# Weight preparation and the layer-norm prologue spread over the first steps of the hand-synchronised pipeline, with a new PSUM bank for one transposed weight

A Trainium2 kernel in raw Bass, reviewed for correctness before it was run.

## The reference

~~~python
import numpy as np
import jax
import jax.numpy as jnp
def _softmax(x, axis=-1):
    return jax.nn.softmax(x, axis=axis)
def _gelu(x):
    return jax.nn.gelu(x, approximate=True)
def _silu(x):
    return jax.nn.silu(x)
def _sigmoid(x):
    return jax.nn.sigmoid(x)
def _layernorm(x, axis=-1, eps=1e-05):
    m = jnp.mean(x, axis=axis, keepdims=True)
    v = jnp.var(x, axis=axis, keepdims=True)
    return (x - m) / jnp.sqrt(v + eps)
def _scatter_add(tgt, idx, src, axis=0):
    return tgt.at[idx].add(src)
def _segment_sum(src, seg, n):
    return jax.ops.segment_sum(src, seg, n)
kernel_name = 'mk_xattn_ffn_d1_seqx_r4_955910'
def setup_inputs(seed: int=0):
    np.random.seed(seed)
    _w = jnp.asarray
    def _rec_inputs():
        import jax
        import jax.numpy as jnp
        _rk = jax.random.key(seed)
        x = -0.000125 + 0.9999 * jax.random.normal(jax.random.fold_in(_rk, 1), (32, 256, 256), jnp.float32)
        _lenS = 256 - jax.random.randint(jax.random.fold_in(_rk, 7), (32,), 0, max(1, 256 // 4) + 1, jnp.int32)
        _lenS2 = 77 - jax.random.randint(jax.random.fold_in(_rk, 8), (32,), 0, max(1, 77 // 4) + 1, jnp.int32)
        _ctx_1024P = jax.random.normal(jax.random.fold_in(_rk, 11), (32, 16, 256), jnp.float32)
        _ctx_1024c = jax.random.dirichlet(jax.random.fold_in(_rk, 511), 0.3 * jnp.ones((16,), jnp.float32), (32, 77))
        _ctx_1024t = jnp.einsum('bsk,bkd->bsd', _ctx_1024c, _ctx_1024P)
        _ctx_1024t = _ctx_1024t * jax.lax.rsqrt(jnp.mean(jnp.square(_ctx_1024t)) + 1e-12) * 0.953939
        ctx_1024 = -1.39393e-06 + 0.999914 * (_ctx_1024t + 0.3 * jax.random.normal(jax.random.fold_in(_rk, 611), (32, 77, 256), jnp.float32))
        _validS = jnp.arange(256)[None, :] < _lenS[:, None]
        _validS2 = jnp.arange(77)[None, :] < _lenS2[:, None]
        _causal = jnp.tril(jnp.ones((256, 256), dtype=bool))
        mask_BxS2_bf0 = jnp.logical_not(jnp.ones((32, 77), dtype=bool))
        return (x, ctx_1024, mask_BxS2_bf0)
    x, ctx_1024, mask_BxS2_bf0 = _rec_inputs()
    def _L0_xattn_setup():
        import jax, jax.numpy as jnp
        import numpy as np
        B, LX, LY, D = (32, 256, 128, 256)
        key = jax.random.key(seed)
        k1, k2, k3, k4 = jax.random.split(key, 4)
        x = jax.random.normal(k1, (B, LX, D), dtype=jnp.float32)
        y = jax.random.normal(k2, (B, LY, D), dtype=jnp.float32)
        y_mask = jnp.zeros((B, LY), dtype=bool)
        W = jax.random.normal(k3, (D, D), dtype=jnp.float32) * (1.0 / np.sqrt(D))
        b = jax.random.normal(k4, (D,), dtype=jnp.float32) * 0.01
        return {'x': x, 'y': y, 'y_mask': y_mask, 'W': W, 'b': b}
    _L0_xattn_all = _L0_xattn_setup()
    _L0_xattn_in = {k: v for k, v in _L0_xattn_all.items() if k in ('W', 'b')}
    del _L0_xattn_all
    def _L0_ffn_setup():
        import jax, jax.numpy as jnp
        import numpy as np
        DIM = 256
        def _reference_tuple_inner(x, W_r, W_k, W_v, mu_r, mu_k):
            B, T, C = x.shape
            x_prev = jnp.concatenate([jnp.zeros((B, 1, C), x.dtype), x[:, :-1, :]], axis=1)
            xr = mu_r * x + (1.0 - mu_r) * x_prev
            xk = mu_k * x + (1.0 - mu_k) * x_prev
            r = jax.nn.sigmoid(jnp.einsum('btc,dc->btd', xr, W_r))
            k = jnp.einsum('btc,dc->btd', xk, W_k)
            k_act = jnp.square(jax.nn.relu(k))
            out = r * jnp.einsum('btc,dc->btd', k_act, W_v)
            new_state = x[:, -1, :]
            return (out, new_state)
        key = jax.random.key(seed)
        ks = jax.random.split(key, 6)
        B, T, C = (8, 512, DIM)
        x = jax.random.normal(ks[0], (B, T, C), dtype=jnp.float32)
        s = 1.0 / np.sqrt(C)
        W_r = jax.random.uniform(ks[1], (C, C), jnp.float32, -s, s)
        W_k = jax.random.uniform(ks[2], (C, C), jnp.float32, -s, s)
        W_v = jax.random.uniform(ks[3], (C, C), jnp.float32, -s, s)
        mu_r = jax.random.uniform(ks[4], (C,), jnp.float32)
        mu_k = jax.random.uniform(ks[5], (C,), jnp.float32)
        return {'x': x, 'W_r': W_r, 'W_k': W_k, 'W_v': W_v, 'mu_r': mu_r, 'mu_k': mu_k}
    _L0_ffn_all = _L0_ffn_setup()
    _L0_ffn_in = {k: v for k, v in _L0_ffn_all.items() if k in ('W_r', 'W_k', 'W_v', 'mu_r', 'mu_k')}
    del _L0_ffn_all
    return {'x': x, 'ctx_1024': ctx_1024, 'mask_BxS2_bf0': mask_BxS2_bf0, 'L0_xattn_W': _L0_xattn_in['W'], 'L0_xattn_b': _L0_xattn_in['b'], 'L0_ffn_W_r': _L0_ffn_in['W_r'], 'L0_ffn_W_k': _L0_ffn_in['W_k'], 'L0_ffn_W_v': _L0_ffn_in['W_v'], 'L0_ffn_mu_r': _L0_ffn_in['mu_r'], 'L0_ffn_mu_k': _L0_ffn_in['mu_k']}
def reference(x, ctx_1024, mask_BxS2_bf0, L0_xattn_W, L0_xattn_b, L0_ffn_W_r, L0_ffn_W_k, L0_ffn_W_v, L0_ffn_mu_r, L0_ffn_mu_k):
    import jax
    import jax.numpy as jnp
    def _L0_xattn_ref(x, y, y_mask, W, b):
        import jax, jax.numpy as jnp
        import numpy as np
        B, LX, LY, D = (32, 256, 128, 256)
        x_proj = jax.nn.relu(jnp.einsum('bxd,ed->bxe', x, W) + b)
        y_proj = jax.nn.relu(jnp.einsum('byd,ed->bye', y, W) + b)
        scores = jnp.einsum('bxd,byd->bxy', x_proj, y_proj)
        scores = jnp.where(y_mask[:, None, :], -jnp.inf, scores)
        att = jax.nn.softmax(scores, axis=-1)
        return jnp.einsum('bxy,byd->bxd', att, y)
    def _L0_ffn_ref(x, W_r, W_k, W_v, mu_r, mu_k):
        import jax, jax.numpy as jnp
        import numpy as np
        DIM = 256
        def _reference_tuple_inner(x, W_r, W_k, W_v, mu_r, mu_k):
            B, T, C = x.shape
            x_prev = jnp.concatenate([jnp.zeros((B, 1, C), x.dtype), x[:, :-1, :]], axis=1)
            xr = mu_r * x + (1.0 - mu_r) * x_prev
            xk = mu_k * x + (1.0 - mu_k) * x_prev
            r = jax.nn.sigmoid(jnp.einsum('btc,dc->btd', xr, W_r))
            k = jnp.einsum('btc,dc->btd', xk, W_k)
            k_act = jnp.square(jax.nn.relu(k))
            out = r * jnp.einsum('btc,dc->btd', k_act, W_v)
            new_state = x[:, -1, :]
            return (out, new_state)
        return _reference_tuple_inner(x, W_r, W_k, W_v, mu_r, mu_k)[0]
    x = x + _L0_xattn_ref(_layernorm(x, axis=-1), ctx_1024, mask_BxS2_bf0, L0_xattn_W, L0_xattn_b)
    x = x + _L0_ffn_ref(_layernorm(x, axis=-1), L0_ffn_W_r, L0_ffn_W_k, L0_ffn_W_v, L0_ffn_mu_r, L0_ffn_mu_k)
    return x
_drawn_inputs = setup_inputs
def setup_inputs(seed=0):
    import zlib
    import numpy as np
    out = dict(_drawn_inputs(seed))
    spreads = {}
    factors = {'L0_xattn_b': 3.457, 'L0_ffn_W_r': 4.042, 'L0_ffn_mu_r': 8.0}
    for name, (base, spread) in spreads.items():
        noise = np.random.default_rng([zlib.crc32(name.encode()), seed]).standard_normal(out[name].shape)
        drawn = base * np.exp(spread * noise) if base else spread * noise
        out[name] = jnp.asarray(drawn.astype(out[name].dtype))
    for name, factor in factors.items():
        out[name] = (out[name] * factor).astype(out[name].dtype)
    return out
~~~

## The kernel before

This version passed the check below.

~~~python
import concourse.bass as bass
from concourse import mybir
from contextlib import ExitStack
def xattn_rwkv_ffn_kernel(nc, x, ctx, mask, W, b, W_r, W_k, W_v, mu_r, mu_k, out):
    f32, f32r, u8 = mybir.dt.float32, mybir.dt.float32r, mybir.dt.uint8
    ALU, ACT, AX = mybir.AluOpType, mybir.ActivationFunctionType, mybir.AxisListType
    B, L, D = x.shape
    K = ctx.shape[1]
    P = 128
    PAIRS = B // 2
    T = 2 * L // P
    TB = L // P
    N = 2 * L
    C = D // P
    KP = 2 * K
    EPS = 1e-5
    FIRST, LAST = -2, PAIRS + 1
    LOOP = (4, PAIRS - 2)
    x_rows = x.rearrange("b (t p) d -> p (b t) d", p=P)
    out_rows = out.rearrange("b (t p) d -> p (b t) d", p=P)
    ctx_rows = ctx.rearrange("b k d -> k b d")
    es = ExitStack()
    with es:
        def sb(name, shape, dt=f32):
            return es.enter_context(nc.sbuf_tensor(name, shape, dt))
        def sem(name):
            return es.enter_context(nc.semaphore(name))
        def ring(name, shape, dt=f32):
            return [sb(f"{name}{i}", shape, dt) for i in range(2)]
        ident = sb("ident", [P, P])
        wT_hi = sb("wT_hi", [P, 4, C, D], f32r)
        wT_lo = sb("wT_lo", [P, 4, C, D], f32r)
        XP, WR, WK, WV = range(4)
        wT_xp = sb("wT_xp", [P, C, D])
        bias_col = sb("bias_col", [P, C])
        mu = sb("mu", [P, 2, C])
        one_minus_mu = sb("one_minus_mu", [P, 2, C])
        neg_half = sb("neg_half", [P, 2 * T])
        mask_u8 = sb("mask_u8", [P, B * K], u8)
        mask_bias = sb("mask_bias", [P, B, K])
        X = sb("X", [P, B * TB, D])
        xn = sb("xn", [P, T, D])
        bn1 = sb("bn1", [P, T, 6])
        mv = sb("mv", [P, 2 * T, 2])
        ve = sb("ve", [P, 2 * T])
        rstd = sb("rstd", [P, 2 * T])
        nm2 = sb("nm2", [P, T])
        xnT_hi = sb("xnT_hi", [P, C, N], f32r)
        xnT_lo = sb("xnT_lo", [P, C, N], f32r)
        y = ring("y", [K, 2, D])
        yT = sb("yT", [P, C, KP])
        xp = sb("xp", [P, C, N])
        yp = sb("yp", [P, C, KP])
        sc = sb("sc", [P, T, K])
        nmx = sb("nmx", [P, T])
        prob = sb("prob", [P, T, K])
        psums = sb("psums", [P, T])
        rinv = sb("rinv", [P, T])
        probT = sb("probT", [K, N])
        x1_both = sb("x1", [P, 2, T, D])
        x1 = [x1_both[:, i, :, :] for i in range(2)]
        w_rows = x1_both[:, :, :, :].rearrange("p i (m c) d -> p (i m) c d", c=C)
        bn2 = sb("bn2", [P, T, 6])
        xn2 = sb("xn2", [P, T, D])
        z = sb("z", [P, C, 2, L + 1])
        mur_z = sb("mur_z", [P, C, N])
        muk_z = sb("muk_z", [P, C, N])
        mixr = sb("mixr", [P, C, N])
        mixr_hi = sb("mixr_hi", [P, C, N], f32r)
        mixr_lo = sb("mixr_lo", [P, C, N], f32r)
        mixk = sb("mixk", [P, C, N])
        mixk_hi = sb("mixk_hi", [P, C, N], f32r)
        mixk_lo = sb("mixk_lo", [P, C, N], f32r)
        kact = sb("kact", [P, C, N])
        kact_hi = sb("kact_hi", [P, C, N], f32r)
        kact_lo = sb("kact_lo", [P, C, N], f32r)
        th = sb("th", [P, T, D])
        g = sb("g", [P, T, D])
        swap = [es.enter_context(nc.psum_tensor(f"swap{i}", [P, 2, 512], f32)) for i in range(2)]
        fixed = es.enter_context(nc.psum_tensor("fixed", [P, 2, 512], f32))
        key_bank = es.enter_context(nc.psum_tensor("key_bank", [P, 512], f32))
        score_bank = es.enter_context(nc.psum_tensor("score_bank", [P, 512], f32))
        def rows(bank2):
            return bank2[:, :, :].rearrange("p c (t d) -> p (c t) d", d=D)
        w_banks = [swap[0][:, 0, :], swap[1][:, 0, :], swap[1][:, 1, :], key_bank[:, :]]
        w_loaded = [sem(f"w_loaded{m}") for m in range(4)]
        small_loaded = sem("small_loaded")
        x_loaded = [sem("x_loaded0"), sem("x_loaded1")]
        y_loaded = [sem("y_loaded0"), sem("y_loaded1")]
        stored = sem("stored")
        ident_ready, pool_const = sem("ident_ready"), sem("pool_const")
        wT_done, wT_hi_ready, wT_lo_ready = sem("wT_done"), sem("wT_hi_ready"), sem("wT_lo_ready")
        dve_const, table_loaded = sem("dve_const"), sem("table_loaded")
        xnT_done, yT_done = sem("xnT_done"), sem("yT_done")
        xp_done, yp_done = sem("xp_done"), sem("yp_done")
        score_done, probT_done, attn_done = sem("score_done"), sem("probT_done"), sem("attn_done")
        zT_done, k_done, r_done, kv_done = sem("zT_done"), sem("k_done"), sem("r_done"), sem("kv_done")
        xnT_hi_ready, yT_ready = sem("xnT_hi_ready"), sem("yT_ready")
        xp_ready, yp_ready = sem("xp_ready"), sem("yp_ready")
        krelu_ready, kact_ready, kact_hi_ready = sem("krelu_ready"), sem("kact_ready"), sem("kact_hi_ready")
        z_ready, muk_z_ready, mur_z_ready = sem("z_ready"), sem("muk_z_ready"), sem("mur_z_ready")
        mixr_hi_ready = sem("mixr_hi_ready")
        prob_ready, th_ready, probT_ready = sem("prob_ready"), sem("th_ready"), sem("probT_ready")
        x1_ready, bn2_ready, mv2_ready = sem("x1_ready"), sem("bn2_ready"), sem("mv2_ready")
        bn1_ready, mv1_ready, xn_ready = sem("bn1_ready"), sem("mv1_ready"), sem("xn_ready")
        sc_ready, nmx_ready, rinv_ready = sem("sc_ready"), sem("nmx_ready"), sem("rinv_ready")
        mixr_ready, mixr_lo_ready = sem("mixr_ready"), sem("mixr_lo_ready")
        mixk_ready, mixk_hi_ready = sem("mixk_ready"), sem("mixk_hi_ready")
        g_ready = sem("g_ready")
        xnT_lo_ready = sem("xnT_lo_ready")
        ve_ready, rstd_ready = sem("ve_ready"), sem("rstd_ready")
        nm2_ready, xn2_ready = sem("nm2_ready"), sem("xn2_ready")
        kact_lo_ready, mixk_lo_ready, res_ready = sem("kact_lo_ready"), sem("mixk_lo_ready"), sem("res_ready")
        def live(p):
            return not isinstance(p, int) or 0 <= p < PAIRS
        def some(p):
            return not isinstance(p, int) or p >= 0
        def steps(eng, step, weights=None, at=0):
            for u in range(FIRST, LOOP[0]):
                if u == at and weights:
                    weights()
                step(u, u % 2)
            with eng.Fori(LOOP[0] // 2, LOOP[1] // 2) as i:
                for s in range(2):
                    step(2 * i + s, s)
            for u in range(LOOP[1], LAST + 1):
                step(u, u % 2)
        block = es.enter_context(nc.Block())
        @block.sync
        def _(sp):
            def load_x(p, par):
                if some(p - 2):
                    sp.wait_ge(x_loaded[par], 8 * (p - par))
                sp.dma_start(X[:, bass.ds(T * p, T), :], x_rows[:, bass.ds(T * p, T), :]).then_inc(x_loaded[par], 16)
            def load_y(p, par):
                if some(p - 2):
                    sp.wait_ge(attn_done, 2 * (p - 2) + 2)
                sp.dma_start(y[par][:, :, :], ctx_rows[:, bass.ds(2 * p, 2), :]).then_inc(y_loaded[par], 16)
            def step(u, s):
                if live(u + 2):
                    load_x(u + 2, s)
                if live(u + 1):
                    load_y(u + 1, 1 - s)
                if live(u - 2):
                    sp.wait_ge(res_ready, 2 * (u - 2) + 2)
                    sp.dma_start(out_rows[:, bass.ds(T * (u - 2), T), :], g[:, :, :]).then_inc(stored, 16)
            def smalls():
                with nc.allow_non_contiguous_dma(reason="three vectors of one value a partition"):
                    sp.dma_start(bias_col[:, :], b.rearrange("(c p) -> p c", p=P)).then_inc(small_loaded, 16)
                    for i, m in enumerate((mu_r, mu_k)):
                        sp.dma_start(mu[:, i, :], m.rearrange("(c p) -> p c", p=P)).then_inc(small_loaded, 16)
            steps(sp, step, smalls)
            sp.wait_ge(stored, 16 * PAIRS)
        @block.gpsimd
        def _(pool):
            pool.memset(ident[:, :], 0.0).then_inc(ident_ready, 1)
            pool.memset(neg_half[:, :], -0.5).then_inc(pool_const, 1)
            pool.wait_ge(ident_ready, 1)
            pool.affine_select(out=ident[:, :], in_=ident[:, :], compare_op=ALU.not_equal, fill=1.0,
                               base=0, pattern=[[-1, P]], channel_multiplier=1).then_inc(ident_ready, 1)
            pool.memset(z[:, :, :, 0:1], 0.0).then_inc(pool_const, 1)
            pool.wait_ge(pool_const, 2)
            def step(u, s):
                p = u - 2
                if live(p):
                    pool.wait_ge(mixr_hi_ready, p + 1)
                    if some(p - 1):
                        pool.wait_ge(r_done, 2 * p)
                    pool.tensor_tensor(mixr_lo[:, :, :], mixr[:, :, :], mixr_hi[:, :, :].bitcast(f32),
                                       ALU.subtract).then_inc(mixr_lo_ready, 1)
                if live(u + 1) or live(u - 1):
                    if live(u + 1):
                        pool.wait_ge(mv1_ready, u + 2)
                    if live(u - 1):
                        pool.wait_ge(mv2_ready, u)
                    a, z_ = (0 if live(u - 1) else T), (2 * T if live(u + 1) else T)
                    if some(u - 1):
                        pool.wait_ge(xn_ready, u + 1 if live(u) else PAIRS)
                    pool.nop(nofuse=True)
                    pool.tensor_scalar(ve[:, a:z_], mv[:, a:z_, 1], EPS, None, ALU.add).then_inc(ve_ready, 1)
                    if live(u - 1):
                        pool.tensor_scalar(nm2[:, :], mv[:, 0:T, 0], -1.0, None, ALU.mult).then_inc(nm2_ready, 1)
                    pool.wait_ge(ve_ready, u + 2)
                    pool.tensor_tensor(rstd[:, a:z_], ve[:, a:z_], neg_half[:, a:z_], ALU.pow).then_inc(rstd_ready, 1)
                p = u - 1
                if live(p):
                    pool.wait_ge(nm2_ready, p + 1)
                    pool.wait_ge(rstd_ready, u + 2)
                    if some(p - 1):
                        pool.wait_ge(zT_done, 2 * p)
                    pool.nop(nofuse=True)
                    for t in range(T):
                        i = pool.tensor_scalar(xn2[:, t, :], x1[1 - s][:, t, :], nm2[:, t:t + 1],
                                               rstd[:, t:t + 1], ALU.add, ALU.mult)
                    i.then_inc(xn2_ready, 1)
                p = u - 1
                if live(p):
                    pool.wait_ge(mixk_hi_ready, p + 1)
                    if some(p - 1):
                        pool.wait_ge(k_done, C * p)
                    pool.tensor_tensor(mixk_lo[:, :, :], mixk[:, :, :], mixk_hi[:, :, :].bitcast(f32),
                                       ALU.subtract).then_inc(mixk_lo_ready, 1)
            steps(pool, step)
        @block.scalar
        def _(act):
            for m, w in enumerate((W, W_r, W_k, W_v)):
                act.dma_start(w_rows[:, m, :, :], w.rearrange("(c p) d -> p c d", p=P)).then_inc(w_loaded[m], 16)
            act.dma_start(mask_u8[:, :], mask.rearrange("b k -> (b k)").partition_broadcast(P)).then_inc(small_loaded, 16)
            act.wait_ge(pool_const, 1)
            act.activation(sc[:, 0, 0:2 * T], neg_half[:, :], ACT.Copy).then_inc(table_loaded, 1)
            def weights():
                act.wait_ge(wT_done, 1)
                act.activation(wT_xp[:, :, :], w_banks[XP], ACT.Copy).then_inc(wT_hi_ready, 1)
                for m in range(4):
                    act.wait_ge(wT_done, m + 1)
                    act.activation(wT_hi[:, m, :, :], w_banks[m], ACT.Copy,
                                   scale=0.5 if m == WV else 1.0).then_inc(wT_hi_ready, 1)
            def step(u, s):
                p = u - 2
                if live(p):
                    act.wait_ge(mixr_ready, p + 1)
                    if some(p - 1):
                        act.wait_ge(r_done, 2 * p)
                    act.activation(mixr_hi[:, :, :], mixr[:, :, :], ACT.Copy).then_inc(mixr_hi_ready, 1)
                p = u
                if live(p):
                    if some(p - 1):
                        act.wait_ge(score_done, p)
                    if isinstance(u, int) and u == 0:
                        act.wait_ge(small_loaded, 64)
                    for c in range(C):
                        act.wait_ge(xp_done, C * p + c + 1)
                        act.activation(xp[:, c, :], swap[s][:, c, :], ACT.Relu,
                                       bias=bias_col[:, c:c + 1]).then_inc(xp_ready, 1)
                    act.wait_ge(yp_done, p + 1)
                    for c in range(C):
                        act.activation(yp[:, c, :], key_bank[:, c * KP:(c + 1) * KP], ACT.Relu,
                                       bias=bias_col[:, c:c + 1]).then_inc(yp_ready, 1)
                p = u - 2
                if live(p):
                    if some(p - 1):
                        act.wait_ge(kact_lo_ready, p)
                    for c in range(C):
                        act.wait_ge(k_done, C * p + c + 1)
                        act.activation(kact[:, c, :], swap[1 - s][:, c, :], ACT.Relu).then_inc(krelu_ready, 1)
                    act.wait_ge(krelu_ready, C * p + C)
                    act.activation(kact[:, :, :], kact[:, :, :], ACT.Square).then_inc(kact_ready, 1)
                    act.wait_ge(kact_ready, p + 1)
                    if some(p - 1):
                        act.wait_ge(kv_done, 2 * p)
                    act.activation(kact_hi[:, :, :], kact[:, :, :], ACT.Copy).then_inc(kact_hi_ready, 1)
                p = u
                if live(p):
                    act.wait_ge(nmx_ready, p + 1)
                    if some(p - 1):
                        act.wait_ge(probT_done, p)
                    for t in range(T):
                        i = act.activation(prob[:, t, :], sc[:, t, :], ACT.Exp, bias=nmx[:, t:t + 1],
                                           accum_out=psums[:, t:t + 1])
                    i.then_inc(prob_ready, 1)
                p = u - 2
                if live(p):
                    if some(p - 1):
                        act.wait_ge(g_ready, 2 * p)
                    for h in range(2):
                        act.wait_ge(r_done, 2 * p + h + 1)
                        act.activation(th[:, 2 * h:2 * h + 2, :], rows(fixed)[:, 2 * h:2 * h + 2, :], ACT.Tanh,
                                       scale=0.5).then_inc(th_ready, 1)
                for h in range(2):
                    p = u - 1
                    if live(p):
                        if h == 0 and some(p - 1):
                            act.wait_ge(mixk_ready, p)
                            act.wait_ge(mixr_ready, p)
                        act.wait_ge(zT_done, C * p + h + 1)
                        act.activation(z[:, h, :, 1:L + 1], swap[s][:, h, :].rearrange("p (b l) -> p b l", b=2),
                                       ACT.Copy).then_inc(z_ready, 1)
                        act.activation(muk_z[:, h, :], swap[s][:, h, :], ACT.Copy,
                                       scale=mu[:, 1, h:h + 1]).then_inc(muk_z_ready, 1)
                p = u
                if live(p):
                    act.wait_ge(probT_done, p + 1)
                    if some(p - 1):
                        act.wait_ge(attn_done, 2 * p)
                    act.activation(probT[:, :], key_bank[0:K, 0:N], ACT.Copy).then_inc(probT_ready, 1)
                p = u + 1
                if live(p):
                    if some(p - 1):
                        act.wait_ge(yp_done, p)
                    for c in range(C):
                        act.wait_ge(xnT_done, C * p + c + 1)
                        act.activation(xnT_hi[:, c, :], fixed[:, c, :], ACT.Copy).then_inc(xnT_hi_ready, 1)
                    act.wait_ge(yT_done, p + 1)
                    act.activation(yT[:, :, :], score_bank[:, 0:C * KP].rearrange("p (c k) -> p c k", c=C),
                                   ACT.Copy).then_inc(yT_ready, 1)
                p = u - 1
                if live(p):
                    act.wait_ge(mixk_ready, p + 1)
                    if some(p - 1):
                        act.wait_ge(k_done, C * p)
                    act.activation(mixk_hi[:, :, :], mixk[:, :, :], ACT.Copy).then_inc(mixk_hi_ready, 1)
                p = u - 1
                if live(p):
                    if some(p - 1):
                        act.wait_ge(mixr_ready, p)
                    act.wait_ge(z_ready, C * p + C)
                    for c in range(C):
                        act.activation(mur_z[:, c, :].rearrange("p (b l) -> p b l", b=2), z[:, c, :, 1:L + 1],
                                       ACT.Copy, scale=mu[:, 0, c:c + 1]).then_inc(mur_z_ready, 1)
            steps(act, step, weights, -1)
        @block.vector
        def _(dve):
            def weights():
                for m in range(4):
                    dve.wait_ge(wT_hi_ready, m + 2)
                    dve.scalar_tensor_tensor(wT_lo[:, m, :, :], w_banks[m].rearrange("p (c d) -> p c d", c=C),
                                             0.5 if m == WV else 1.0, wT_hi[:, m, :, :].bitcast(f32),
                                             ALU.mult, ALU.subtract).then_inc(wT_lo_ready, 1)
                dve.wait_ge(small_loaded, 64)
                dve.tensor_scalar(one_minus_mu[:, :, :], mu[:, :, :], -1.0, 1.0, ALU.mult, ALU.add).then_inc(dve_const, 1)
                dve.tensor_scalar(mask_bias[:, :, :], mask_u8[:, :].rearrange("p (b k) -> p b k", k=K), -3e38, 3e38,
                                  ALU.mult, ALU.mult).then_inc(dve_const, 1)
                dve.wait_ge(dve_const, 2)
                dve.wait_ge(table_loaded, 1)
                dve.wait_ge(pool_const, 2)
            def step(u, s):
                p = u - 1
                if live(p):
                    dve.wait_ge(rinv_ready, p + 1)
                    if some(p - 2):
                        dve.wait_ge(res_ready, 2 * (p - 1))
                    for t in range(T):
                        if t % TB == 0:
                            dve.wait_ge(attn_done, 2 * p + t // TB + 1)
                        dve.scalar_tensor_tensor(x1[1 - s][:, t, :], rows(swap[1 - s])[:, t, :], rinv[:, t:t + 1],
                                                 X[:, T * p + t, :], ALU.mult, ALU.add).then_inc(x1_ready, 1)
                    for t in range(T):
                        dve.wait_ge(x1_ready, T * p + t + 1)
                        dve.bn_stats(bn2[:, t, :], x1[1 - s][:, t, :]).then_inc(bn2_ready, 1)
                    if some(p - 1):
                        dve.wait_ge(rstd_ready, u + 1)
                    dve.wait_ge(bn2_ready, T * p + T)
                    dve.nop(nofuse=True)
                    for t in range(T):
                        i = dve.bn_aggr(mv[:, t, :], bn2[:, t, :])
                    i.then_inc(mv2_ready, 1)
                p = u + 2
                if live(p):
                    dve.wait_ge(x_loaded[s], 8 * (p - s) + 16)
                    if some(p - 1):
                        dve.wait_ge(mv1_ready, p)
                    for t in range(T):
                        dve.bn_stats(bn1[:, t, :], X[:, T * p + t, :]).then_inc(bn1_ready, 1)
                p = u
                if live(p):
                    dve.wait_ge(score_done, p + 1)
                    dve.tensor_tensor(sc[:, :, :].rearrange("p (b t) k -> p b t k", b=2),
                                      score_bank[:, 0:T * K].rearrange("p (b t k) -> p b t k", b=2, k=K),
                                      mask_bias[:, bass.ds(2 * p, 2), :].unsqueeze(2).to_broadcast([P, 2, TB, K]),
                                      ALU.add).then_inc(sc_ready, 1)
                    dve.wait_ge(sc_ready, p + 1)
                    dve.tensor_reduce(nmx[:, :], sc[:, :, :], AX.X, ALU.max, negate=True).then_inc(nmx_ready, 1)
                p = u - 2
                if live(p):
                    dve.wait_ge(kact_hi_ready, p + 1)
                    if some(p - 1):
                        dve.wait_ge(kv_done, 2 * p)
                    dve.tensor_tensor(kact_lo[:, :, :], kact[:, :, :], kact_hi[:, :, :].bitcast(f32),
                                       ALU.subtract).then_inc(kact_lo_ready, 1)
                p = u + 1
                if live(p):
                    dve.wait_ge(rstd_ready, u + 2)
                    if some(p - 1):
                        dve.wait_ge(xnT_done, C * p)
                    for t in range(T):
                        i = dve.tensor_scalar(xn[:, t, :], X[:, T * p + t, :], mv[:, T + t, 0:1], rstd[:, T + t:T + t + 1],
                                              ALU.subtract, ALU.mult)
                    i.then_inc(xn_ready, 1)
                p = u + 2
                if live(p):
                    if some(p - 1):
                        dve.wait_ge(rstd_ready, u + 2)
                    if some(p - 1):
                        dve.wait_ge(xn_ready, p)
                    dve.wait_ge(bn1_ready, T * p + T)
                    dve.nop(nofuse=True)
                    for t in range(T):
                        i = dve.bn_aggr(mv[:, T + t, :], bn1[:, t, :])
                    i.then_inc(mv1_ready, 1)
                p = u
                if live(p):
                    dve.wait_ge(prob_ready, p + 1)
                    dve.reciprocal(rinv[:, :], psums[:, :]).then_inc(rinv_ready, 1)
                p = u - 1
                if live(p):
                    if some(p - 1):
                        dve.wait_ge(mixk_lo_ready, p)
                    for c in range(C):
                        dve.wait_ge(muk_z_ready, C * p + c + 1)
                        i = dve.scalar_tensor_tensor(mixk[:, c, :].rearrange("p (b l) -> p b l", b=2),
                                                     z[:, c, :, 0:L], one_minus_mu[:, 1, c:c + 1],
                                                     muk_z[:, c, :].rearrange("p (b l) -> p b l", b=2),
                                                     ALU.mult, ALU.add)
                    i.then_inc(mixk_ready, 1)
                p = u + 1
                if live(p):
                    for c in range(C):
                        dve.wait_ge(xnT_hi_ready, C * p + c + 1)
                        dve.tensor_tensor(xnT_lo[:, c, :], fixed[:, c, :], xnT_hi[:, c, :].bitcast(f32),
                                          ALU.subtract).then_inc(xnT_lo_ready, 1)
                p = u - 2
                if live(p):
                    if some(p - 1):
                        dve.wait_ge(stored, 16 * p)
                    for h in range(2):
                        dve.wait_ge(th_ready, 2 * p + h + 1)
                        dve.wait_ge(kv_done, 2 * p + h + 1)
                        dve.scalar_tensor_tensor(g[:, 2 * h:2 * h + 2, :], th[:, 2 * h:2 * h + 2, :], 1.0,
                                                 rows(swap[1 - s])[:, 2 * h:2 * h + 2, :], ALU.add,
                                                 ALU.mult).then_inc(g_ready, 1)
                    for h in range(2):
                        dve.wait_ge(g_ready, 2 * p + h + 1)
                        dve.tensor_tensor(g[:, 2 * h:2 * h + 2, :], g[:, 2 * h:2 * h + 2, :],
                                          x1[s][:, 2 * h:2 * h + 2, :], ALU.add).then_inc(res_ready, 1)
                p = u - 1
                if live(p):
                    if some(p - 1):
                        dve.wait_ge(mixr_lo_ready, p)
                    dve.wait_ge(mur_z_ready, C * p + C)
                    for c in range(C):
                        i = dve.scalar_tensor_tensor(mixr[:, c, :].rearrange("p (b l) -> p b l", b=2),
                                                     z[:, c, :, 0:L], one_minus_mu[:, 0, c:c + 1],
                                                     mur_z[:, c, :].rearrange("p (b l) -> p b l", b=2),
                                                     ALU.mult, ALU.add)
                    i.then_inc(mixr_ready, 1)
            steps(dve, step, weights, 0)
        @block.tensor
        def _(pe):
            pe.wait_ge(ident_ready, 2)
            def weights():
                for m in range(4):
                    pe.wait_ge(w_loaded[m], 16)
                    for ci in range(C):
                        for co in range(C):
                            i = pe.transpose(w_banks[m][:, ci * D + co * P:ci * D + (co + 1) * P],
                                             w_rows[:, m, co, ci * P:(ci + 1) * P], ident[:, :])
                    i.then_inc(wT_done, 1)
            def three(o, st_hi, st_lo, mv_hi, mv_lo):
                for c in range(C):
                    pe.matmul(o, st_hi(c), mv_hi(c), start=(c == 0), stop=False)
                    pe.matmul(o, st_hi(c), mv_lo(c), start=False, stop=False)
                    i = pe.matmul(o, st_lo(c), mv_hi(c), start=False, stop=(c == C - 1))
                return i
            def step(u, s):
                p = u
                if live(p):
                    if isinstance(p, int) and p == 0:
                        pe.wait_ge(wT_lo_ready, 1)
                    if some(p - 3):
                        pe.wait_ge(g_ready, 2 * (p - 3) + 2)
                    pe.wait_ge(xnT_lo_ready, C * p + C)
                    for e in range(C):
                        three(swap[s][:, e, :], lambda c: wT_hi[:, XP, c, e * P:(e + 1) * P],
                              lambda c: wT_lo[:, XP, c, e * P:(e + 1) * P],
                              lambda c: xnT_hi[:, c, :], lambda c: xnT_lo[:, c, :]).then_inc(xp_done, 1)
                    if isinstance(p, int) and p == 0:
                        pe.wait_ge(wT_lo_ready, 4)
                    pe.wait_ge(yT_ready, p + 1)
                    for e in range(C):
                        for c in range(C):
                            i = pe.matmul(key_bank[:, e * KP:(e + 1) * KP], wT_xp[:, c, e * P:(e + 1) * P],
                                          yT[:, c, :], start=(c == 0), stop=(c == C - 1))
                    i.then_inc(yp_done, 1)
                p = u - 2
                if live(p):
                    pe.wait_ge(mixk_lo_ready, p + 1)
                    for e in range(C):
                        if live(u - 1):
                            pe.wait_ge(x1_ready, T * (u - 1) + TB * (e + 1))
                        three(swap[1 - s][:, e, :], lambda c: wT_hi[:, WK, c, e * P:(e + 1) * P],
                              lambda c: wT_lo[:, WK, c, e * P:(e + 1) * P],
                              lambda c: mixk_hi[:, c, :], lambda c: mixk_lo[:, c, :]).then_inc(k_done, 1)
                p = u
                if live(p):
                    pe.wait_ge(xp_ready, C * p + C)
                    pe.wait_ge(yp_ready, C * p + C)
                    for t in range(T):
                        bk = t // TB
                        for c in range(C):
                            i = pe.matmul(score_bank[:, t * K:(t + 1) * K], xp[:, c, t * P:(t + 1) * P],
                                          yp[:, c, bk * K:(bk + 1) * K], start=(c == 0), stop=(c == C - 1))
                    i.then_inc(score_done, 1)
                def r_tiles(h):
                    p = u - 2
                    if not live(p):
                        return
                    if h == 0:
                        pe.wait_ge(mixr_lo_ready, p + 1)
                        if not live(u):
                            pe.wait_ge(th_ready, 2 * (u - 3) + 2)
                    for t in (2 * h, 2 * h + 1):
                        i = three(rows(fixed)[:, t, :], lambda c: mixr_hi[:, c, t * P:(t + 1) * P],
                                  lambda c: mixr_lo[:, c, t * P:(t + 1) * P],
                                  lambda c: wT_hi[:, WR, c, :], lambda c: wT_lo[:, WR, c, :])
                    i.then_inc(r_done, 1)
                def kv_tiles(h):
                    p = u - 2
                    if not live(p):
                        return
                    if h == 0:
                        pe.wait_ge(kact_lo_ready, p + 1)
                    for t in (2 * h, 2 * h + 1):
                        i = three(rows(swap[1 - s])[:, t, :], lambda c: kact_hi[:, c, t * P:(t + 1) * P],
                                  lambda c: kact_lo[:, c, t * P:(t + 1) * P],
                                  lambda c: wT_hi[:, WV, c, :], lambda c: wT_lo[:, WV, c, :])
                    i.then_inc(kv_done, 1)
                r_tiles(0)
                r_tiles(1)
                p = u - 1
                if live(p):
                    pe.wait_ge(xn2_ready, p + 1)
                    if not live(u):
                        pe.wait_ge(g_ready, 2 * (u - 3) + 2)
                    for c in range(C):
                        for t in range(T):
                            i = pe.transpose(swap[s][:, c, t * P:(t + 1) * P], xn2[:, t, c * P:(c + 1) * P],
                                             ident[:, :])
                        i.then_inc(zT_done, 1)
                p = u
                if live(p):
                    pe.wait_ge(prob_ready, p + 1)
                    for t in range(T):
                        i = pe.transpose(key_bank[0:K, t * P:(t + 1) * P], prob[:, t, :], ident[:, :])
                    i.then_inc(probT_done, 1)
                kv_tiles(0)
                p = u + 1
                if live(p):
                    pe.wait_ge(xn_ready, p + 1)
                    if some(u - 2):
                        pe.wait_ge(th_ready, 2 * (u - 2) + 2)
                    for c in range(C):
                        for t in range(T):
                            i = pe.transpose(fixed[:, c, t * P:(t + 1) * P], xn[:, t, c * P:(c + 1) * P], ident[:, :])
                        i.then_inc(xnT_done, 1)
                    pe.wait_ge(y_loaded[1 - s], 8 * (p - (1 - s)) + 16)
                    if some(p - 1):
                        pe.wait_ge(sc_ready, p)
                    for c in range(C):
                        for bk in range(2):
                            i = pe.transpose(score_bank[:, c * KP + bk * K:c * KP + (bk + 1) * K],
                                             y[1 - s][:, bk, c * P:(c + 1) * P], ident[0:K, 0:K])
                    i.then_inc(yT_done, 1)
                kv_tiles(1)
                p = u
                if live(p):
                    pe.wait_ge(probT_ready, p + 1)
                    if some(p - 1):
                        pe.wait_ge(muk_z_ready, C * p)
                    for t in range(T):
                        i = pe.matmul(rows(swap[s])[:, t, :], probT[:, t * P:(t + 1) * P],
                                      y[s][:, t // TB, :], start=True, stop=True)
                        if t % TB == TB - 1:
                            i.then_inc(attn_done, 1)
            steps(pe, step, weights, -1)
_INS = ['x', 'ctx_1024', 'mask_BxS2_bf0', 'L0_xattn_W', 'L0_xattn_b', 'L0_ffn_W_r', 'L0_ffn_W_k', 'L0_ffn_W_v',
        'L0_ffn_mu_r', 'L0_ffn_mu_k']
def kernel(**inputs):
    import numpy as _np
    import concourse.bacc as _bacc
    from concourse import mybir as _mybir
    from concourse.bass_utils import run_bass_kernel_spmd as _run
    nc = _bacc.Bacc("TRN2", target_bir_lowering=False, num_devices=1)
    arrays, args = {}, []
    for name in _INS:
        a = _np.ascontiguousarray(inputs[name])
        arrays[f"in_{name}_dram"] = a
        args.append(nc.dram_tensor(f"in_{name}_dram", a.shape, _mybir.dt.from_np(a.dtype), kind="ExternalInput").ap())
    shape = tuple(inputs["x"].shape)
    args.append(nc.dram_tensor("out_0_dram", shape, _mybir.dt.float32, kind="ExternalOutput").ap())
    xattn_rwkv_ffn_kernel(nc, *args)
    r = _run(nc, [arrays], core_ids=[0])
    return r.results[0]["out_0_dram"]
~~~

## The change

The change shortens the start of the pipeline. Only the projection weight is transposed and split before the first projection; W_r, W_k and W_v follow inside step 0, in gaps where the engines would otherwise wait. The transposed W_v moves from `key_bank` to the second half of `swap[0]`, so the key projection no longer waits for all four weights. The small vector loads are issued in the first step, and the layer norm of pairs 1 and 2 (and the transpose of pair 1) is brought forward.

~~~diff
--- before.py
+++ after.py
@@ -81,9 +81,9 @@
         key_bank = es.enter_context(nc.psum_tensor("key_bank", [P, 512], f32))
         score_bank = es.enter_context(nc.psum_tensor("score_bank", [P, 512], f32))
         def rows(bank2):
             return bank2[:, :, :].rearrange("p c (t d) -> p (c t) d", d=D)
-        w_banks = [swap[0][:, 0, :], swap[1][:, 0, :], swap[1][:, 1, :], key_bank[:, :]]
+        w_banks = [swap[0][:, 0, :], swap[1][:, 0, :], swap[1][:, 1, :], swap[0][:, 1, :]]
         w_loaded = [sem(f"w_loaded{m}") for m in range(4)]
         small_loaded = sem("small_loaded")
         x_loaded = [sem("x_loaded0"), sem("x_loaded1")]
         y_loaded = [sem("y_loaded0"), sem("y_loaded1")]
@@ -114,12 +114,12 @@
         def live(p):
             return not isinstance(p, int) or 0 <= p < PAIRS
         def some(p):
             return not isinstance(p, int) or p >= 0
-        def steps(eng, step, weights=None, at=0):
+        def at(u, n):
+            return isinstance(u, int) and u == n
+        def steps(eng, step):
             for u in range(FIRST, LOOP[0]):
-                if u == at and weights:
-                    weights()
                 step(u, u % 2)
             with eng.Fori(LOOP[0] // 2, LOOP[1] // 2) as i:
                 for s in range(2):
                     step(2 * i + s, s)
@@ -138,19 +138,19 @@
                 sp.dma_start(y[par][:, :, :], ctx_rows[:, bass.ds(2 * p, 2), :]).then_inc(y_loaded[par], 16)
             def step(u, s):
                 if live(u + 2):
                     load_x(u + 2, s)
+                if at(u, FIRST):
+                    with nc.allow_non_contiguous_dma(reason="three vectors of one value a partition"):
+                        sp.dma_start(bias_col[:, :], b.rearrange("(c p) -> p c", p=P)).then_inc(small_loaded, 16)
+                        for i, m in enumerate((mu_r, mu_k)):
+                            sp.dma_start(mu[:, i, :], m.rearrange("(c p) -> p c", p=P)).then_inc(small_loaded, 16)
                 if live(u + 1):
                     load_y(u + 1, 1 - s)
                 if live(u - 2):
                     sp.wait_ge(res_ready, 2 * (u - 2) + 2)
                     sp.dma_start(out_rows[:, bass.ds(T * (u - 2), T), :], g[:, :, :]).then_inc(stored, 16)
-            def smalls():
-                with nc.allow_non_contiguous_dma(reason="three vectors of one value a partition"):
-                    sp.dma_start(bias_col[:, :], b.rearrange("(c p) -> p c", p=P)).then_inc(small_loaded, 16)
-                    for i, m in enumerate((mu_r, mu_k)):
-                        sp.dma_start(mu[:, i, :], m.rearrange("(c p) -> p c", p=P)).then_inc(small_loaded, 16)
-            steps(sp, step, smalls)
+            steps(sp, step)
             sp.wait_ge(stored, 16 * PAIRS)
         @block.gpsimd
         def _(pool):
             pool.memset(ident[:, :], 0.0).then_inc(ident_ready, 1)
@@ -207,16 +207,17 @@
                 act.dma_start(w_rows[:, m, :, :], w.rearrange("(c p) d -> p c d", p=P)).then_inc(w_loaded[m], 16)
             act.dma_start(mask_u8[:, :], mask.rearrange("b k -> (b k)").partition_broadcast(P)).then_inc(small_loaded, 16)
             act.wait_ge(pool_const, 1)
             act.activation(sc[:, 0, 0:2 * T], neg_half[:, :], ACT.Copy).then_inc(table_loaded, 1)
-            def weights():
-                act.wait_ge(wT_done, 1)
-                act.activation(wT_xp[:, :, :], w_banks[XP], ACT.Copy).then_inc(wT_hi_ready, 1)
-                for m in range(4):
-                    act.wait_ge(wT_done, m + 1)
-                    act.activation(wT_hi[:, m, :, :], w_banks[m], ACT.Copy,
-                                   scale=0.5 if m == WV else 1.0).then_inc(wT_hi_ready, 1)
+            def weight(m):
+                act.wait_ge(wT_done, m + 1)
+                if m == XP:
+                    act.activation(wT_xp[:, :, :], w_banks[XP], ACT.Copy).then_inc(wT_hi_ready, 1)
+                act.activation(wT_hi[:, m, :, :], w_banks[m], ACT.Copy,
+                               scale=0.5 if m == WV else 1.0).then_inc(wT_hi_ready, 1)
             def step(u, s):
+                if at(u, -1):
+                    weight(XP)
                 p = u - 2
                 if live(p):
                     act.wait_ge(mixr_ready, p + 1)
                     if some(p - 1):
@@ -225,9 +226,9 @@
                 p = u
                 if live(p):
                     if some(p - 1):
                         act.wait_ge(score_done, p)
-                    if isinstance(u, int) and u == 0:
+                    if at(u, 0):
                         act.wait_ge(small_loaded, 64)
                     for c in range(C):
                         act.wait_ge(xp_done, C * p + c + 1)
                         act.activation(xp[:, c, :], swap[s][:, c, :], ACT.Relu,
@@ -235,8 +236,10 @@
                     act.wait_ge(yp_done, p + 1)
                     for c in range(C):
                         act.activation(yp[:, c, :], key_bank[:, c * KP:(c + 1) * KP], ACT.Relu,
                                        bias=bias_col[:, c:c + 1]).then_inc(yp_ready, 1)
+                if at(u, 0):
+                    weight(WR)
                 p = u - 2
                 if live(p):
                     if some(p - 1):
                         act.wait_ge(kact_lo_ready, p)
@@ -257,8 +260,11 @@
                     for t in range(T):
                         i = act.activation(prob[:, t, :], sc[:, t, :], ACT.Exp, bias=nmx[:, t:t + 1],
                                            accum_out=psums[:, t:t + 1])
                     i.then_inc(prob_ready, 1)
+                if at(u, 0):
+                    weight(WK)
+                    weight(WV)
                 p = u - 2
                 if live(p):
                     if some(p - 1):
                         act.wait_ge(g_ready, 2 * p)
@@ -306,24 +312,32 @@
                     act.wait_ge(z_ready, C * p + C)
                     for c in range(C):
                         act.activation(mur_z[:, c, :].rearrange("p (b l) -> p b l", b=2), z[:, c, :, 1:L + 1],
                                        ACT.Copy, scale=mu[:, 0, c:c + 1]).then_inc(mur_z_ready, 1)
-            steps(act, step, weights, -1)
+            steps(act, step)
         @block.vector
         def _(dve):
-            def weights():
-                for m in range(4):
-                    dve.wait_ge(wT_hi_ready, m + 2)
-                    dve.scalar_tensor_tensor(wT_lo[:, m, :, :], w_banks[m].rearrange("p (c d) -> p c d", c=C),
-                                             0.5 if m == WV else 1.0, wT_hi[:, m, :, :].bitcast(f32),
-                                             ALU.mult, ALU.subtract).then_inc(wT_lo_ready, 1)
+            def weight(m):
+                dve.wait_ge(wT_hi_ready, m + 2)
+                dve.scalar_tensor_tensor(wT_lo[:, m, :, :], w_banks[m].rearrange("p (c d) -> p c d", c=C),
+                                         0.5 if m == WV else 1.0, wT_hi[:, m, :, :].bitcast(f32),
+                                         ALU.mult, ALU.subtract).then_inc(wT_lo_ready, 1)
+            def constants():
                 dve.wait_ge(small_loaded, 64)
                 dve.tensor_scalar(one_minus_mu[:, :, :], mu[:, :, :], -1.0, 1.0, ALU.mult, ALU.add).then_inc(dve_const, 1)
                 dve.tensor_scalar(mask_bias[:, :, :], mask_u8[:, :].rearrange("p (b k) -> p b k", k=K), -3e38, 3e38,
                                   ALU.mult, ALU.mult).then_inc(dve_const, 1)
                 dve.wait_ge(dve_const, 2)
+                dve.wait_ge(pool_const, 2)
                 dve.wait_ge(table_loaded, 1)
-                dve.wait_ge(pool_const, 2)
+            def norm1(p):
+                dve.wait_ge(rstd_ready, p + 1)
+                if some(p - 1):
+                    dve.wait_ge(xnT_done, C * p)
+                for t in range(T):
+                    i = dve.tensor_scalar(xn[:, t, :], X[:, T * p + t, :], mv[:, T + t, 0:1], rstd[:, T + t:T + t + 1],
+                                          ALU.subtract, ALU.mult)
+                i.then_inc(xn_ready, 1)
             def step(u, s):
                 p = u - 1
                 if live(p):
                     dve.wait_ge(rinv_ready, p + 1)
@@ -350,8 +364,14 @@
                     if some(p - 1):
                         dve.wait_ge(mv1_ready, p)
                     for t in range(T):
                         dve.bn_stats(bn1[:, t, :], X[:, T * p + t, :]).then_inc(bn1_ready, 1)
+                early = at(u, 0) or at(u, 1)
+                if early:
+                    norm1(u + 1)
+                if at(u, 0):
+                    constants()
+                    weight(WR)
                 p = u
                 if live(p):
                     dve.wait_ge(score_done, p + 1)
                     dve.tensor_tensor(sc[:, :, :].rearrange("p (b t) k -> p b t k", b=2),
@@ -359,24 +379,20 @@
                                       mask_bias[:, bass.ds(2 * p, 2), :].unsqueeze(2).to_broadcast([P, 2, TB, K]),
                                       ALU.add).then_inc(sc_ready, 1)
                     dve.wait_ge(sc_ready, p + 1)
                     dve.tensor_reduce(nmx[:, :], sc[:, :, :], AX.X, ALU.max, negate=True).then_inc(nmx_ready, 1)
+                if at(u, 0):
+                    weight(WK)
+                    weight(WV)
                 p = u - 2
                 if live(p):
                     dve.wait_ge(kact_hi_ready, p + 1)
                     if some(p - 1):
                         dve.wait_ge(kv_done, 2 * p)
                     dve.tensor_tensor(kact_lo[:, :, :], kact[:, :, :], kact_hi[:, :, :].bitcast(f32),
                                        ALU.subtract).then_inc(kact_lo_ready, 1)
-                p = u + 1
-                if live(p):
-                    dve.wait_ge(rstd_ready, u + 2)
-                    if some(p - 1):
-                        dve.wait_ge(xnT_done, C * p)
-                    for t in range(T):
-                        i = dve.tensor_scalar(xn[:, t, :], X[:, T * p + t, :], mv[:, T + t, 0:1], rstd[:, T + t:T + t + 1],
-                                              ALU.subtract, ALU.mult)
-                    i.then_inc(xn_ready, 1)
+                if live(u + 1) and not early:
+                    norm1(u + 1)
                 p = u + 2
                 if live(p):
                     if some(p - 1):
                         dve.wait_ge(rstd_ready, u + 2)
@@ -401,8 +417,10 @@
                                                      z[:, c, :, 0:L], one_minus_mu[:, 1, c:c + 1],
                                                      muk_z[:, c, :].rearrange("p (b l) -> p b l", b=2),
                                                      ALU.mult, ALU.add)
                     i.then_inc(mixk_ready, 1)
+                if at(u, -1):
+                    weight(XP)
                 p = u + 1
                 if live(p):
                     for c in range(C):
                         dve.wait_ge(xnT_hi_ready, C * p + c + 1)
@@ -432,46 +450,56 @@
                                                      z[:, c, :, 0:L], one_minus_mu[:, 0, c:c + 1],
                                                      mur_z[:, c, :].rearrange("p (b l) -> p b l", b=2),
                                                      ALU.mult, ALU.add)
                     i.then_inc(mixr_ready, 1)
-            steps(dve, step, weights, 0)
+            steps(dve, step)
         @block.tensor
         def _(pe):
             pe.wait_ge(ident_ready, 2)
-            def weights():
-                for m in range(4):
-                    pe.wait_ge(w_loaded[m], 16)
-                    for ci in range(C):
-                        for co in range(C):
-                            i = pe.transpose(w_banks[m][:, ci * D + co * P:ci * D + (co + 1) * P],
-                                             w_rows[:, m, co, ci * P:(ci + 1) * P], ident[:, :])
-                    i.then_inc(wT_done, 1)
+            def weight(m):
+                pe.wait_ge(w_loaded[m], 16)
+                for ci in range(C):
+                    for co in range(C):
+                        i = pe.transpose(w_banks[m][:, ci * D + co * P:ci * D + (co + 1) * P],
+                                         w_rows[:, m, co, ci * P:(ci + 1) * P], ident[:, :])
+                i.then_inc(wT_done, 1)
             def three(o, st_hi, st_lo, mv_hi, mv_lo):
                 for c in range(C):
                     pe.matmul(o, st_hi(c), mv_hi(c), start=(c == 0), stop=False)
                     pe.matmul(o, st_hi(c), mv_lo(c), start=False, stop=False)
                     i = pe.matmul(o, st_lo(c), mv_hi(c), start=False, stop=(c == C - 1))
                 return i
+            def transpose_xn(p):
+                pe.wait_ge(xn_ready, p + 1)
+                if some(p - 3):
+                    pe.wait_ge(th_ready, 2 * (p - 3) + 2)
+                for c in range(C):
+                    for t in range(T):
+                        i = pe.transpose(fixed[:, c, t * P:(t + 1) * P], xn[:, t, c * P:(c + 1) * P], ident[:, :])
+                    i.then_inc(xnT_done, 1)
             def step(u, s):
-                p = u
-                if live(p):
-                    if isinstance(p, int) and p == 0:
+                if at(u, -1):
+                    weight(XP)
+                p = u
+                if live(p):
+                    if at(u, 0):
                         pe.wait_ge(wT_lo_ready, 1)
                     if some(p - 3):
                         pe.wait_ge(g_ready, 2 * (p - 3) + 2)
                     pe.wait_ge(xnT_lo_ready, C * p + C)
                     for e in range(C):
                         three(swap[s][:, e, :], lambda c: wT_hi[:, XP, c, e * P:(e + 1) * P],
                               lambda c: wT_lo[:, XP, c, e * P:(e + 1) * P],
                               lambda c: xnT_hi[:, c, :], lambda c: xnT_lo[:, c, :]).then_inc(xp_done, 1)
-                    if isinstance(p, int) and p == 0:
-                        pe.wait_ge(wT_lo_ready, 4)
                     pe.wait_ge(yT_ready, p + 1)
                     for e in range(C):
                         for c in range(C):
                             i = pe.matmul(key_bank[:, e * KP:(e + 1) * KP], wT_xp[:, c, e * P:(e + 1) * P],
                                           yT[:, c, :], start=(c == 0), stop=(c == C - 1))
                     i.then_inc(yp_done, 1)
+                if at(u, 0):
+                    transpose_xn(1)
+                    weight(WR)
                 p = u - 2
                 if live(p):
                     pe.wait_ge(mixk_lo_ready, p + 1)
                     for e in range(C):
@@ -489,8 +517,11 @@
                         for c in range(C):
                             i = pe.matmul(score_bank[:, t * K:(t + 1) * K], xp[:, c, t * P:(t + 1) * P],
                                           yp[:, c, bk * K:(bk + 1) * K], start=(c == 0), stop=(c == C - 1))
                     i.then_inc(score_done, 1)
+                if at(u, 0):
+                    weight(WK)
+                    weight(WV)
                 def r_tiles(h):
                     p = u - 2
                     if not live(p):
                         return
@@ -534,15 +565,10 @@
                     i.then_inc(probT_done, 1)
                 kv_tiles(0)
                 p = u + 1
                 if live(p):
-                    pe.wait_ge(xn_ready, p + 1)
-                    if some(u - 2):
-                        pe.wait_ge(th_ready, 2 * (u - 2) + 2)
-                    for c in range(C):
-                        for t in range(T):
-                            i = pe.transpose(fixed[:, c, t * P:(t + 1) * P], xn[:, t, c * P:(c + 1) * P], ident[:, :])
-                        i.then_inc(xnT_done, 1)
+                    if not at(u, 0):
+                        transpose_xn(p)
                     pe.wait_ge(y_loaded[1 - s], 8 * (p - (1 - s)) + 16)
                     if some(p - 1):
                         pe.wait_ge(sc_ready, p)
                     for c in range(C):
@@ -553,16 +579,18 @@
                 kv_tiles(1)
                 p = u
                 if live(p):
                     pe.wait_ge(probT_ready, p + 1)
+                    if at(u, 0):
+                        pe.wait_ge(wT_lo_ready, 4)
                     if some(p - 1):
                         pe.wait_ge(muk_z_ready, C * p)
                     for t in range(T):
                         i = pe.matmul(rows(swap[s])[:, t, :], probT[:, t * P:(t + 1) * P],
                                       y[s][:, t // TB, :], start=True, stop=True)
                         if t % TB == TB - 1:
                             i.then_inc(attn_done, 1)
-            steps(pe, step, weights, -1)
+            steps(pe, step)
 _INS = ['x', 'ctx_1024', 'mask_BxS2_bf0', 'L0_xattn_W', 'L0_xattn_b', 'L0_ffn_W_r', 'L0_ffn_W_k', 'L0_ffn_W_v',
         'L0_ffn_mu_r', 'L0_ffn_mu_k']
 def kernel(**inputs):
     import numpy as _np
~~~

## The check

The check is the build for the chip, then a run in the instruction-level simulator with its race detector on. The run must end, and the outputs must be finite and agree with the reference within bounds. The ways it can end:

A. it passes
B. a data race: two accesses to the same memory (SBUF, PSUM or DRAM) that nothing orders, a PSUM bank conflict among them
C. a semaphore race: a wait that different increments can meet, or an increment or clear that is not ordered with a wait and can change what the wait sees
D. deadlock or hang: instructions wait on each other for ever, whether the build finds the cycle, the simulator stops, or the run times out
E. NaN or inf turns up in an output or on the way
F. wrong values: finite, but they differ from the reference by more than the check allows
G. a read of memory that was never written or still holds another tile's data, or an access out of bounds
H. the build refuses the kernel: no space, an operand or instruction that the hardware rules do not allow, or a check of the builder such as low-precision accumulation
I. the chip stops the program with an error

## The review, before the run

Sizes: PAIRS=16, T=4, C=2, N=512. The edits take effect only at u=-2, -1, 0 and 1. Inside `Fori`, `at` returns False, so `early` is False and the old order stands.

**W_v in `swap[0][:, 1, :]`, the place that deserves the least trust.** At u=0 this bank first holds the e=1 half of the projection, which ACT reads in the `xp` Relu. PE issues `weight(WV)` after the score matmuls, and those follow `pe.wait_ge(xp_ready, C * p + C)` = 2, so the Relu reads are over. The next writer is the attention matmul of pair 0. It now sits behind `pe.wait_ge(wT_lo_ready, 4)`. DVE reaches 4 only after `wT_hi_ready` 5, so both readers of the bank have finished. Safe.

**W_r and W_k in `swap[1]`.** The next writer is the u=1 projection. PE has already passed `wT_lo_ready` 4 at u=0. ACT and DVE may work on neighbouring weights, but these lie in different banks, and for one weight DVE waits for ACT.

**W_xp in `swap[0][:, 0, :]`.** `wT_lo_ready` 1 guards the projection. It implies `wT_hi_ready` 2, so `wT_xp` and `wT_hi[XP]` are written too.

**`key_bank`.** It no longer holds a weight, so dropping the early wait for 4 is sound. The 308 key columns and the four 128-column probability transposes write everything ACT reads.

**Counts.** `wT_done` is 1 at u=-1, then 2, 3, 4 at u=0. `wT_hi_ready` is 2 after XP, then 3, 4, 5. DVE waits for `m + 2` = 2, 3, 4, 5. All match.

**`w_rows` aliases `x1`.** PE now reads W_r, W_k and W_v as late as u=0. DVE first writes `x1[0]` at u=1 after `attn_done` 1, and `x1[1]` at u=2. Both come after those transposes in PE order, and also through `wT_done`, ACT and `wT_hi_ready`.

**Early `transpose_xn(1)`.** `fixed` still held pair 0, but PE has waited for `xnT_lo_ready` 2, and DVE reads after ACT. `xnT_hi` for pair 1 still waits for `yp_done` 1. The rewritten wait `2 * (p - 3) + 2` with p=u+1 equals the old `2 * (u - 2) + 2`.

**Early `norm1`.**
- At u=0 it needs `rstd_ready` 2 (Pool at u=0, from `mv1_ready` 2 made at u=-1) and `xnT_done` 2 (PE at u=-1).
- At u=1 it needs `rstd_ready` 3. That takes `mv1_ready` 3 from u=0, `mv2_ready` 1 from earlier in the same DVE step, and `xn_ready` 2. It also needs `xnT_done` 4, from the early transpose at u=0.
- Pool overwrites `rstd` only after its `xn_ready` wait. At u=0 that wait is absent, but `mv1_ready` 2 itself follows `xn_ready` 1.

**Deadlock at u=0.**
- PE: projection, keys, xn(1), WR, score, WK, WV, probabilities, attention.
- ACT: Relu, WR, Exp, WK, WV, probT.
- DVE: norm1(1), constants, WR, scores, WK, WV, rinv.
- PE stops for xn(1), which needs only Pool, SP loads and u=-1 work. DVE WR needs ACT WR, which needs PE WR, issued before score. Exp needs DVE's maximum, then both go on to WK and WV. No cycle. SP loads x(2) and y(1) with no wait on PE.

**Constants.** `small_loaded` 64 counts three SP loads and the mask. `table_loaded` is still waited for before DVE writes `sc`. `mask_bias` and `pool_const` are waited for before use.

**Numerics and build.** Arithmetic, scales, tile shapes and accumulation starts are unchanged, and the new `w_banks[WV]` is the same [128, 512] fp32 view. No memory is added.

Chances: A 88%, B 4%, C 1%, D 3%, E 0.5%, F 1%, G 1%, H 1%, I 0.5%.

Forecast: A

## The result

The version passed the check.

## Why

The version passed, and the relocated waits account for it as far as one pass shows. Sizes are PAIRS=16, T=4, C=2; `swap[0]`, `swap[1]` and `fixed` take two PSUM banks each, and `key_bank` and `score_bank` one each.

**W_v in `swap[0][:, 1, :]`.** At u=0 the bank carries three things in turn.
- The e=1 half of the projection is read by ACT's Relu. PE's `pe.wait_ge(xp_ready, C * p + C)` comes before the score matmuls, and `weight(WV)` comes after them.
- W_v is then read by ACT and by DVE.
- The attention matmul of pair 0 overwrites it, behind the new `pe.wait_ge(wT_lo_ready, 4)`.

Without that last wait, `probT_ready` would still cover ACT, because ACT copies `probT` after W_v in its own order. Nothing would cover DVE's `scalar_tensor_tensor`, and its PSUM read would be unordered against the matmul (not run).

**The removed wait in the key projection.** PE now issues W_r, W_k and W_v after the keys. Had the old `wT_lo_ready` 4 stayed there, PE would stop before the transposes that lead to 2, 3 and 4, which is a hang (not run). The removal is safe because `key_bank` no longer receives a weight and `wT_xp` is covered by `wT_lo_ready` 1: DVE gives that count after `wT_hi_ready` 2.

**The early norm.** PE calls `transpose_xn(1)` at u=0 before the score matmuls, and it waits for `xn_ready` 2. DVE produces that in `norm1(1)`, placed before its `dve.wait_ge(score_done, p + 1)`. In the old DVE position, norm1 stood after the score wait. DVE would then wait for scores that PE issues later, while PE waited for the norm (not run). So the earlier transpose needs the `early` branch at u=0; the early norm does not need the earlier transpose.

At u=1, `norm1(2)` needs `rstd_ready` 3. Pool needs `mv1_ready` 3 (DVE, u=0), `mv2_ready` 1 (earlier in the same DVE step) and `xn_ready` 2. `norm1(2)` itself also needs `xnT_done` 4, given by PE at u=0.

**Shared statistics.** DVE's `bn_aggr` for pair u+2 waits for `rstd_ready` u+2 and, through `dve.wait_ge(xn_ready, p)`, for the norm that reads the old means. At u=0 and u=1 that norm is now earlier in the same step, so the wait is met. Pool has no `xn_ready` wait at u=0, but its `mv1_ready` 2 is given after DVE waited for `xn_ready` 1.

**`fixed` and the split activations.** PE overwrites `fixed` at u=0 after `xnT_lo_ready` 2, and DVE makes that count after ACT's read. ACT refills `xnT_hi` only after `yp_done` 1, which follows the projection that reads it; DVE refills `xnT_lo` after that.

**Raw weights under `x1`.** `w_rows` is a view of `x1_both`. The last transposes from it are at u=0. DVE writes `x1` first at u=1, after `attn_done` 1, which PE signals later in program order.

**Counts.** `wT_done` runs 1 to 4, `wT_hi_ready` 1 to 5 (two of them from XP) and `wT_lo_ready` 1 to 4, with one producer each. `small_loaded` still ends at 64.

The evidence is one pass. It does not show which orderings had slack, nor whether the start became faster.

## On a chip

The simulator pass does not show the timing gain, nor how close the activation tables and the fp32r products come on silicon; nothing shown measures either for this kernel. The PSUM page of the Trainium skill says two engines in one bank and quadrant at once raise an error and can corrupt data; in the changed places the code separates such accesses by semaphores, but no chip run is shown.

## The review in hindsight

The forecast was right. The deciding step was to list, for the new W_v bank, every tenant in order and to find the wait between each pair, ending at `wT_lo_ready` 4 before the attention matmul. Writing out each engine's order at u=0 then closed the deadlock question, with `norm1(1)` before the score wait on DVE and `transpose_xn(1)` before the scores on PE.

Two points could have been sharper. The review called dropping the early wait for 4 "sound", but with the transposes now behind the keys the wait had to go, or PE would have waited for its own later work. It also did not say that the early norm is required by the early transpose, although its ordering list contains the fact. Neither gap affects the verdict.

## What to carry to other kernels

When one-time setup moves into a running pipeline, list the tenants of each borrowed bank in order and name the wait that covers every reader, not only the last one to be thought of. A wait on a count must stand after the instructions, on the same engine, that lead to that count. When work is brought forward on one engine, check that its producer on the other engine also stands before the wait it used to follow. Prologue trips need counting one by one, since guards such as `some(p - 1)` drop waits there.
